# A change to a kernel

A Trainium2 kernel in raw Bass. Each change is traced through the code before it is run; then its result is given, and at the end why.

## The inputs

From the reference program:

~~~python
kernel_name = 'mk_conv_attn_hybrid_d2_conv_nchw256_r2_608108'
~~~

The reference program's inputs, by name, type and shape:

~~~text
x: float32 [8, 128, 32, 32]
L0_conv_wq: float32 [16, 128]
L0_conv_bq: float32 [16]
L0_conv_wk: float32 [16, 128]
L0_conv_bk: float32 [16]
L0_conv_wv: float32 [128, 128]
L0_conv_bv: float32 [128]
L1_attn_g_in_w: float32 [384, 128]
L1_attn_g_in_b: float32 [384]
L1_attn_g_out_w: float32 [128, 128]
L1_attn_g_out_b: float32 [128]
L1_attn_t_in_w: float32 [384, 128]
L1_attn_t_in_b: float32 [384]
L1_attn_t_out_w: float32 [128, 128]
L1_attn_t_out_b: float32 [128]
L1_attn_fus_w1: float32 [256, 256]
L1_attn_fus_b1: float32 [256]
L1_attn_fus_w2: float32 [128, 256]
L1_attn_fus_b2: float32 [128]
L1_attn_ffn_w1: float32 [256, 128]
L1_attn_ffn_b1: float32 [256]
L1_attn_ffn_w2: float32 [128, 256]
L1_attn_ffn_b2: float32 [128]
L1_attn_gn_g: float32 [128]
L1_attn_gn_b: float32 [128]
L1_attn_fn_g: float32 [128]
L1_attn_fn_b: float32 [128]
L1_ffn_gate_w: float32 [128, 8]
L1_ffn_gate_b: float32 [8]
L1_ffn_w1: float32 [8, 128, 512]
L1_ffn_b1: float32 [8, 512]
L1_ffn_w2: float32 [8, 512, 128]
L1_ffn_b2: float32 [8, 128]
~~~

## The kernel

This version passes the check below. Parts that the changes do not touch are left out, as marked.

~~~python
from contextlib import ExitStack
import numpy as np
import concourse.bass as bass
from concourse import mybir
F32 = mybir.dt.float32
BF16 = mybir.dt.bfloat16
U32 = mybir.dt.uint32
ALU = mybir.AluOpType
ACT = mybir.ActivationFunctionType
AX = mybir.AxisListType
P = 128
B = 8
N = 1024
C = 128
NT = N // P
HT = NT // 2
HN = N // 2
D = 16
HEADS = C // D
# ... lines 20 to 32 left out
KROWS = TERMS * D
# ... lines 34 to 37 left out
CAP = (5 * B * N) // (4 * E)
CT = CAP // P
FF = 512
FC = FF // P
# ... lines 42 to 46 left out
ONEHOT_STEP = 6
ROUTE_STEPS = 23
NORM_STEPS = 5
# ... lines 50 to 76 stand in the diff
    [("o_tokens", q, h) for q in range(QUADS) for h in range(2)]
    + [("o_channels", w, h) for w in range(2) for h in range(2)]
    + [u for h in range(2) for u in [("fuse1", 0, h), ("fuse1", 1, h), ("fuse2", h)]]
# ... lines 80 to 82 left out
TAIL_TURN = {u: n for n, u in enumerate(TAIL_USES)}
TAIL_COUNT = (B - 1) * (len(TAIL_USES) + 2) + 2
# ... lines 85 to 87 left out
END_TURN = {u: n for n, u in enumerate(END_USES)}
# ... lines 89 to 91 left out
PARTS = {
    "score_tile": [("pe", 0.22, 0.22), ("act", 0.54, 0.1)],
    "pv_group": [("pe", 1.0, 0.25)],
    "weights": [("sp", 3.0, 15.0), ("pe", 8.0, 0.2), ("dve", 8.0, 0.2), ("act", 0.1, 0.2)],
# ... lines 96 to 99 left out
    "load_x": [("sp", 0.4, 9.0)],
    "x_tokens": [("pe", 0.5, 0.3), ("act", 0.55, 0.1)],
    "conv_qk": [("pe", 0.9, 0.3), ("act", 1.25, 0.1)],
    "split": [("dve", 1.3, 0.2), ("act", 1.0, 0.2)],
    "split_low0": [("dve", 1.3, 0.2), ("sp", 0.4, 4.5)],
    "split_low": [("dve", 1.3, 0.2), ("sp", 1.3, 4.5)],
    "conv_stacks": [("sp", 5.5, 2.5)],
    "conv_v": [("pe", 0.87, 0.3), ("dve", 0.6, 0.1)],
    "conv_max": [("pe", 0.22, 0.22), ("dve", 0.6, 0.1)],
    "conv_guard": [("dve", 1.2, 0.1), ("pe", 0.1, 0.3), ("act", 0.3, 0.2), ("sp", 2.1, 2.5)],
    "conv_exp": [("pe", 0.22, 0.22), ("act", 0.54, 0.1)],
    "conv_pv": [("pe", 1.85, 0.25), ("dve", 0.5, 0.1)],
    "a_channels": [("pe", 0.45, 0.3), ("act", 0.54, 0.1)],
# ... lines 113 to 120 stand in the diff
    "recall": [("sp", 0.9, 8.5)],
    "bias": [("pool", 4.9, 0.2)],
    "local_dot": [("sp", 0.9, 6.0), ("pool", 3.6, 0.2)],
# ... lines 124 to 165 left out
EARLIER = {"head": 0.0, "maxima": 5.0, "scores": 0.0, "tail": 0.0, "local": 1.0}
# ... lines 167 to 173 left out
class Steps:
    def __init__(self):
        self.steps = []
        self.found = {}
        self.uses = {}
        self.keep_from = None
        self.keeps_on = False
    def add(self, chain, ahead, step, *before, banks=None, at=0.0):
        n = len(self.steps)
        deps = [(self.found[x], None) for x in before if x in self.found]
        held = None
        if banks:
            name, count = banks
            uses = self.uses.setdefault(name, [])
            if len(uses) >= count:
                held = uses[-count]
# ... lines 190 to 195 stand in the diff
        for n, (chain, ahead, step, deps, held, from_) in enumerate(self.steps):
            for k, (engine, time, arrives) in enumerate(PARTS[step[0]]):
                b = set()
                if k:
                    b.add(len(parts) - 1)
# ... lines 201 to 206 left out
                last_in[chain, engine] = len(parts)
                if engine == "pe":
                    part_of[n, "read"] = len(parts) + (1 if k + 1 < len(PARTS[step[0]]) else 0)
                part_of[n, "end"] = len(parts)
                parts.append((engine, time + BESIDES[engine], arrives, (ahead, step)))
                early.append(EARLIER.get(chain, 0.0))
                ready.append(from_)
                before.append(b)
        way = [0.0] * len(parts)
        for k in reversed(range(len(parts))):
            way[k] += parts[k][1] + parts[k][2]
            for b in before[k]:
                way[b] = max(way[b], way[k])
        done, free, orders = {}, {}, {}
        opens, left = [[] for _ in parts], [len(b) for b in before]
        for k, b in enumerate(before):
            for x in b:
                opens[x].append(k)
        todo = [k for k in range(len(parts)) if not left[k]]
        while todo:
            at = {}
            for k in todo:
                at[k] = max([free.get(parts[k][0], 0.0), ready[k]] + [done[b] for b in before[k]])
            first = min(at.values())
            k = min((k for k in at if at[k] <= first + TOGETHER), key=lambda k: (-way[k] - early[k], k))
            engine, time, arrives, step = parts[k]
            gap = at[k] - free.get(engine, 0.0)
            if engine == "pe" and self.keeps_on and step[1][0].startswith("end_") and gap > KEEP_OVER:
                orders[engine].append((step[0], ("end_keep_on", int(gap * KEEP_SHARE / KEEP_TAKES))))
# ... lines 236 to 238 left out
            orders.setdefault(engine, []).append(step)
            todo.remove(k)
            for x in opens[k]:
                left[x] -= 1
                if not left[x]:
                    todo.append(x)
# ... lines 245 to 265 stand in the diff
    s.add("head", a, ("stats_t", h), (a, ("conv_pv", HT * h + HT - 1)))
    s.add("head", a, ("norm_t", h), (a, ("stats_t", h)), (a - 1, ("keep",)))
def conv_half(s, a, h, ps=HEAD_PS):
    for j in range(NT):
        conv_exp(s, a, h, j, ps, (a, ("conv_pv", HT - 1)))
    for i in range(HT * h, HT * h + HT):
        conv_pv(s, a, i, ps)
    conv_norm(s, a, h)
def first_conv(s, a, ps):
    for use in FIRST_CONV:
        if use[0] == "conv_exp":
            conv_exp(s, a, use[1], use[2], ps)
        else:
            conv_pv(s, a, use[1], ps)
            if use[1] % HT == HT - 1:
                conv_norm(s, a, use[1] // HT)
def head_b(s, a, ps=HEAD_PS):
    s.add("head", a, ("keep",), (a, ("norm_t", 1)))
    for h in range(2):
# ... lines 285 to 295 stand in the diff
              (a, ("query_stacks", quad, t // (TILES // 2))), banks=MAX_PS)
    s.add("maxima", a, ("guard", quad), (a, ("max_tile", quad, TILES - 1)), banks=MAX_PS)
    s.add("maxima", a, ("guard_rows", quad), (a, ("guard", quad)),
          (a, ("guard_rows", 0)) if quad else (a - 1, ("guard_rows", 1)))
def scores(s, a, quad):
# ... lines 301 to 307 left out
    for n in range(TILES):
        s.add("scores", a, ("score_tile", quad, n), (a, ("guard_rows", quad)), (a, ("pv_group", quad, n // QH - 2)),
              banks=SCORE_PS)
# ... lines 311 to 313 left out
def local_attention(s, a):
    for g in range(NT // 2):
        s.add("local", a, ("local_dot", g), (a, ("local_out", g - 1)) if g else (a - 1, ("local_out", NT // 2 - 1)),
              (a, ("local_qkv", NT - 2)), (a, ("local_qkv", NT - 1)))
# ... lines 318 to 320 left out
def tail_a(s, a):
    for q in range(QUADS):
        for h in range(2):
            s.add("tail", a, ("o_tokens", q, h), (a, ("o_copy", q, h)), banks=TAIL_PS)
    s.add("tail", a, ("recall",), (a, ("keep",)), (a - 1, ("store_t2",)))
# ... lines 326 to 365 left out
def values(s, a):
    for h in range(2):
        s.add("tail", a, ("global_v", h), (a, ("a_channels", 1)), (a - 1, ("pv_group", 1, GROUPS - 1)), banks=TAIL_PS)
def end_of_half(s, a, h):
    chain, ps = f"end{h}", (f"end{h}", 2)
    def add(name, *args, ps=None, before=()):
        s.add(chain, a, ("end_" + name, h, *args), *before, banks=ps)
# ... lines 373 to 399 left out
def all_steps():
    s = Steps()
    s.add("x", 0, ("load_x",))
    s.add("x", 0, ("weights",))
    head_a(s, 0, EARLY_PS)
    s.add("x", 1, ("load_x",), (0, ("conv_v", 1)))
    first_conv(s, 0, EARLY_PS)
    head_b(s, 0, EARLY_PS)
    stacks(s, 0, 0)
    stacks(s, 0, 1)
    values(s, 0)
    head_a(s, 1, EARLY_PS)
    conv_half(s, 1, 0, EARLY_PS)
    maxima(s, 0, 0)
    for a in range(B):
        if a + 2 < B:
            s.add("x", a + 2, ("load_x",), (a + 1, ("conv_v", 1)))
        if a:
            tail_a(s, a - 1)
            tail_b(s, a - 1)
        local_attention(s, a)
        maxima(s, a, 1)
        if a + 1 < B:
            conv_half(s, a + 1, 1)
            head_b(s, a + 1)
        scores(s, a, 0)
        scores(s, a, 1)
        if a + 1 < B:
            stacks(s, a + 1, 0)
            maxima(s, a + 1, 0)
            stacks(s, a + 1, 1)
            values(s, a + 1)
        if a + 2 < B:
            head_a(s, a + 2)
            conv_half(s, a + 2, 0)
    s.add("tail", B - 1, ("recall",), (B - 1, ("keep",)), (B - 2, ("store_t2",)))
    s.add("tail", B - 1, ("bias",), (B - 1, ("recall",)))
# ... lines 437 to 443 stand in the diff
    x_b = x.rearrange("b c h w -> b c (h w)")
    out_b = out.rearrange("b c h w -> b c (h w)")
    parts_d = nc.dram_tensor("parts_d", [B, 3, 2 * D, N], BF16).ap()
    gparts_d = nc.dram_tensor("gparts_d", [B, 2, HEADS, 3, D, N], BF16).ap()
    kv_d = nc.dram_tensor("kv_d", [B, N + 2 * PAD, 2 * C], F32)
    kv_a = kv_d.ap()
    ql_d = nc.dram_tensor("ql_d", [B, N, C], F32).ap()
    kept_d = nc.dram_tensor("kept_d", [B, 2, P, NT, C], F32).ap()
    t2_d = nc.dram_tensor("t2_d", [B * N, C], F32).ap()
    rows_d = nc.dram_tensor("rows_d", [E * CAP, ROW], F32).ap()
    ctx = ExitStack()
    with ctx:
        def sb(name, shape, dt=F32):
            return ctx.enter_context(nc.sbuf_tensor(name, shape, dt))
        def sem(name):
            return ctx.enter_context(nc.semaphore(name))
        bank = [ctx.enter_context(nc.psum_tensor(f"bank{i}", [P, HN], F32)) for i in range(8)]
        early_ps = [bank[k] for k in EARLY_BANKS]
# ... lines 462 to 475 left out
        cqkT = sb("cqkT", [P, 2 * D])
# ... lines 477 to 493 left out
        x_cm = sb("x_cm", [P, N])
        split_x = sb("split_x", [P, N])
        parts = sb("parts", [P, 3, N], BF16)
        cq_stack = sb("cq_stack", [P, N], BF16)
        ck_stack = sb("ck_stack", [P, N], BF16)
        cprob = sb("cprob", [P, NT, HN])
        cv_tok = sb("cv_tok", [P, NT, C + 1])
        t_tok = sb("t_tok", [P, NT, C])
        a_tok = sb("a_tok", [P, NT, C])
# ... lines 503 to 563 left out
        w1_e = [m[:, 0:FF] for m in (x_cm, split_x)]
        w2_e = [m[:, FF:2 * FF].rearrange("p (f c) -> p f c", c=C) for m in (x_cm, split_x)]
# ... lines 566 to 568 left out
        odd_e = hid[:, :, :].rearrange("p a b -> p (a b)")[:, 0:3 * HN].rearrange("p (k n) -> p k n", k=3).bitcast(U32)
# ... lines 570 to 572 left out
        end_tanh = [[cprob[:, 2 * h + m, :] for m in range(2)] for h in range(2)]
        end_half = [[cprob[:, 4 + 2 * h + m, :] for m in range(2)] for h in range(2)]
        end_grecip = [sb(f"end_grecip{h}", [P, HT, QH]) for h in range(2)]
        end_mv = [sb(f"end_mv{h}", [P, HT, 2]) for h in range(2)]
        nat = cprob[:, :, :].rearrange("p a b -> p (a b)")
        fin_tok = [m[:, HT * h:HT * h + HT, :] for m in (a_tok, t_old) for h in range(2)]
        fin_cm = [hid[:, k, h * HN:(h + 1) * HN] for k in range(2) for h in range(2)]
# ... lines 580 to 588 left out
        x_in = sem("x_in")
        kept = sem("kept")
        recalled = sem("recalled")
        head_full = sem("head_full")
        head_free = [sem(f"head_free{k}") for k in range(len(EARLY_BANKS))]
        split_step = sem("split_step")
        split_out = sem("split_out")
        gsplit_out = sem("gsplit_out")
        cstacks_in = sem("cstacks_in")
        cguard_step = sem("cguard_step")
        cguard_in = sem("cguard_in")
        cpv_made = sem("cpv_made")
        crecip_made = sem("crecip_made")
# ... lines 602 to 677 left out
        fin_made = [sem(f"fin_made{k}") for k in range(ENDS)]
        fin_out = [sem(f"fin_out{k}") for k in range(ENDS)]
        def after(eng, s, count):
# ... lines 681 to 693 stand in the diff
            return early_ps[k], head_full
        def head_filled(eng, b, use):
            after(eng, head_full, head_turn(b, use) + 1)
# ... lines 697 to 702 left out
            after(eng, head_free[k], n + 1)
        def key_slot(b, quad):
            return k_stack[(QUADS * b + quad) % KEY_SLOTS]
# ... lines 706 to 711 stand in the diff
            if isinstance(b, int) and b == 0 and h == 1:
                return prob[:, :, :, :].rearrange("p a b c -> p (a b) c")
            return cprob[:, :, :]
        def tail_done(eng, b, use):
            after(eng, tail_free, tail_count(b, use) + 1)
        def tail_count(b, use):
            if use[0] == "global_v":
                return (0 if isinstance(b, int) and b == 0 else (b - 1) * (TAIL_TURNS + 2) + 2) + use[1]
# ... lines 720 to 726 left out
        def end_read_once(eng, h, *use):
            n = END_TURN[use]
            eng.wait_ge(end_free[h][n % 2], sum(END_READERS[n % 2:n:2]) + 1)
# ... lines 730 to 736 stand in the diff
        BIAS_ROWS = ["conv", "gq", "gk", "go", "to", "fus0", "fus1", "ffn0", "ffn1"]
        COL = {n: i for i, n in enumerate(BIAS_ROWS)}
        NAT = [("cqk", None, 2 * D), ("cv", wv, P), ("bias", None, len(BIAS_ROWS))]
# ... lines 740 to 759 left out
        TARGET["bias"] = cols[:, 0:len(BIAS_ROWS)]
# ... lines 761 to 765 left out
        def _(sp):
            def n_at(i, rows_=P, first=0):
                return nat[first:first + rows_, i * C:(i + 1) * C]
# ... lines 769 to 792 left out
            loads += [(gn_cols[:, k:k + 1], v.rearrange("(c a) -> c a", a=1)) for k, v in enumerate((gn_g, gn_b))]
            assert len(loads) == WEIGHT_LOADS, len(loads)
            assert first_loads == FIRST_LOADS, first_loads
            sp.dma_start(x_cm[:, :], x_b[0]).then_inc(x_in, 16)
            for dst, src in loads[:FIRST_LOADS]:
                sp.dma_start(dst, src).then_inc(first_in, 16)
            def weights(b):
                for dst, src in loads[FIRST_LOADS:]:
                    sp.dma_start(dst, src).then_inc(weights_in, 16)
            def zero_scratch():
                sp.wait_ge(consts_made, 1)
                for n in range(B):
# ... lines 805 to 809 left out
            def load_x(b):
                if isinstance(b, int) and b == 0:
                    return
                head_filled(sp, b - 1, ("conv_v", 1))
                sp.dma_start(x_cm[:, :], x_b[b]).then_inc(x_in, 16)
            def keep(b):
                after(sp, a_made, (b + 1) * 2)
                sp.dma_start(kept_d[b, 0], t_tok[:, :, :]).then_inc(kept, 16)
                sp.dma_start(kept_d[b, 1], a_tok[:, :, :]).then_inc(kept, 16)
            def recall(b):
                after(sp, kept, (b + 1) * 32)
                sp.dma_start(t_old[:, :, :], kept_d[b, 0]).then_inc(recalled, 16)
                sp.dma_start(a_old[:, :, :], kept_d[b, 1]).then_inc(recalled, 16)
# ... lines 823 to 832 stand in the diff
                after(sp, split_out, b * 16 + 16)
                for r in range(TERMS):
                    sp.dma_start(cq_stack[D * r:D * r + D, :], parts_d[b, Q_PART[r], 0:D, :])\
                      .then_inc(cstacks_in, 16)
                    sp.dma_start(ck_stack[D * r:D * r + D, :], parts_d[b, K_PART[r], D:2 * D, :])\
                      .then_inc(cstacks_in, 16)
                if isinstance(b, int) and b == 0:
                    zero_scratch()
            def conv_guard(b):
                head_done(sp, b, ("conv_guard",))
# ... lines 843 to 845 left out
            def local_qkv(b, i):
                head_done(sp, b, ("local_qkv", i))
# ... lines 848 to 850 left out
            def stack_runs(b, w, st, quad, n, in_sem):
                src = gparts_d[b, w].rearrange("h s d n -> (s d) h n")
                for r, part, k in RUNS[w]:
                    sp.dma_start(st[D * r:D * (r + k), :, n],
                                 src[D * part:D * (part + k), quad * QH:(quad + 1) * QH, n]).then_inc(in_sem, 16)
            def query_stacks(b, quad, h):
                if b:
                    after(sp, score_full, (b - 1) * 2 * TILES + quad * TILES + TILES // 2 * (h + 1))
                after(sp, gsplit_out, b * 96 + 48)
                stack_runs(b, 0, q_stack[quad], quad, slice(h * HN, (h + 1) * HN), queries_in[quad][h])
            def key_stacks(b, quad):
                after(sp, score_full, (2 * b + quad - KEY_SLOTS + 1) * TILES)
                after(sp, gsplit_out, b * 96 + 96)
                stack_runs(b, 1, key_slot(b, quad), quad, slice(0, N), keys_in[quad])
            def guard_rows(b, quad):
                after(sp, max_free, b * 2 * (TILES + 1) + (quad + 1) * (TILES + 1))
                for s in range(3):
                    dst = q_stack[quad][KROWS + s:KROWS + s + 1, :, :].rearrange("a h (t p) -> a (h t) p", p=P)
                    sp.dma_start(dst, gneg_rows[s * QH * NT:(s + 1) * QH * NT, :]).then_inc(guard_in[quad], 16)
            def local_dot(b, g):
                if not (isinstance(b, int) and b == 0 and g == 0):
# ... lines 872 to 889 left out
            walk("sp", dict(end_store=end_store, load_x=load_x, weights=weights, keep=keep, recall=recall, split_low=split_low, split_low0=split_low0, conv_stacks=conv_stacks,
                          conv_guard=conv_guard, local_qkv=local_qkv, key_stacks=key_stacks, query_stacks=query_stacks,
# ... lines 892 to 911 left out
            sp.wait_ge(rows_out, B * NT * 16)
# ... lines 913 to 925 left out
        def _(pool):
# ... lines 927 to 971 left out
            def factors(st, m, scale, shift, stats_sem, free_sem, step_sem, made_sem, n, used):
# ... lines 973 to 990 left out
                tt(shift, m[:, 0, :], scale, ALU.mult).then_inc(made_sem, 1)
# ... lines 992 to 1020 left out
            def bias(b):
# ... lines 1022 to 1070 left out
            pool.wait_ge(t2_out, (B - 1) * 16)
            pool.wait_ge(end_t2_out, 2 * 16)
            for e in range(E):
                for i in range(CT):
                    if i * P % HN == 0:
                        pool.wait_ge(ey_made[i * P // HN], e + 1)
# ... lines 1077 to 1080 left out
        def _(pe):
# ... lines 1082 to 1094 left out
            def weights(b):
# ... lines 1096 to 1100 left out
                for k, w in enumerate("gt"):
                    mm(bank[6 + k][:, 0:2 * C], nat[:, WO[w] * C:(WO[w] + 1) * C], f1T[k], start=True, stop=True)\
                        .then_inc(weights_filled, 1)
                for m in range(2):
                    for k, name in enumerate(("go", "to")):
# ... lines 1106 to 1109 left out
            def x_tokens(b, h):
                ps, full = head_fill(pe, b, ("x_tokens", h))
                after(pe, x_in, (b + 1) * 16)
                for i in range(HT):
                    last = turn(ps[:, i * C:(i + 1) * C], x_cm[:, (HT * h + i) * P:(HT * h + i + 1) * P])
                last.then_inc(full, 1)
            def conv_qk(b, h):
                ps, full = head_fill(pe, b, ("conv_qk", h))
                mm(ps[0:2 * D, :], cqkT[:, :], x_cm[:, h * HN:(h + 1) * HN], start=True, stop=True).then_inc(full, 1)
            def conv_v(b, h):
                ps, full = head_fill(pe, b, ("conv_v", h))
                for i in range(HT):
                    last = mm(ps[:, i * C:(i + 1) * C], x_cm[:, (HT * h + i) * P:(HT * h + i + 1) * P], cvw[:, :],
                              start=True, stop=True)
                last.then_inc(full, 1)
            def conv_max(b, t):
                ps, full = head_fill(pe, b, ("conv_max", t))
# ... lines 1127 to 1129 left out
                mm(ps[:, :], cq_stack[0:KROWS, i * P:(i + 1) * P], ck_stack[0:KROWS, j * HN:(j + 1) * HN],
                   start=True, stop=True).then_inc(full, 1)
            def conv_guard(b):
                ps, full = head_fill(pe, b, ("conv_guard",))
                if isinstance(b, int) and b == 0:
# ... lines 1135 to 1138 left out
            def conv_exp(b, h, j):
                ps, full = head_fill(pe, b, ("conv_exp", h, j))
                if h == 0 and j == 0:
                    after(pe, cguard_in, (b + 1) * 48)
                mm(ps[:, :], ck_stack[0:KM, j * P:(j + 1) * P], cq_stack[0:KM, h * HN:(h + 1) * HN],
                   start=True, stop=True).then_inc(full, 1)
            def conv_pv(b, i):
                ps, full = head_fill(pe, b, ("conv_pv", i))
                if i % HT == 0:
                    head_done(pe, b, ("conv_exp", i // HT, NT - 1))
# ... lines 1149 to 1152 left out
            def a_channels(b, h):
# ... lines 1154 to 1158 left out
            def global_qk(b, w, h):
                ps, full = head_fill(pe, b, ("global_qk", w, h))
                head_done(pe, b, ("a_channels", h))
                mm(ps[:, :], gT[:, w, :], a_cm[:, h * HN:(h + 1) * HN], start=True, stop=True).then_inc(full, 1)
            def local_qkv(b, i):
# ... lines 1164 to 1180 left out
            def max_tile(b, quad, n):
# ... lines 1182 to 1187 left out
                mm(max_ps[max_bank(n)][:, :], q_stack[quad][0:KROWS, h, i * P:(i + 1) * P],
                   key_slot(b, quad)[0:KROWS, h, j * HN:(j + 1) * HN], start=True, stop=True).then_inc(max_full, 1)
# ... lines 1190 to 1194 left out
            def score_tile(b, quad, n):
# ... lines 1196 to 1204 left out
                mm(score_ps[n % 2][:, :], key_slot(b, quad)[0:KM, h, j * P:(j + 1) * P],
                   q_stack[quad][0:KM, h, half * HN:(half + 1) * HN], start=True, stop=True).then_inc(score_full, 1)
# ... lines 1207 to 1281 left out
            def end_fill(h, *use):
# ... lines 1283 to 1287 left out
                else:
                    pe.wait_ge(max_free, B * 2 * (TILES + 1))
# ... lines 1290 to 1362 left out
            walk("pe", dict(end_keep_on=end_keep_on, end_o_tokens=end_o_tokens, end_o_channels=end_o_channels, end_fuse1=end_fuse1,
                          end_fuse2=end_fuse2, end_x1_channels=end_x1_channels, end_ffn1=end_ffn1, end_ffn2=end_ffn2,
                          end_n2_channels=end_n2_channels, end_logits=end_logits, end_ranks=end_ranks, weights=weights, x_tokens=x_tokens, conv_qk=conv_qk, conv_v=conv_v, conv_max=conv_max,
                          conv_guard=conv_guard, conv_exp=conv_exp, conv_pv=conv_pv, a_channels=a_channels,
                          global_qk=global_qk, local_qkv=local_qkv, global_v=global_v, max_tile=max_tile,
# ... lines 1368 to 1414 left out
            with pe.Fori(0, 2 * B // ENDS) as r:
# ... lines 1416 to 1422 left out
        def _(act):
            def to(dst, src, **kw):
                return nc.scalar.activation(dst, src, ACT.Identity if kw else ACT.Copy, **kw)
            act.wait_ge(ident_made, 2)
            to(warm[:, :], ident[:, 0:1])
            act.wait_ge(weights_used, FIRST)
            def weights(b):
                act.wait_ge(weights_used, len(NAT) + 5)
            def x_tokens(b, h):
                ps, free = head_read(act, b, ("x_tokens", h))
                if h == 0 and not (isinstance(b, int) and b == 0):
                    after(act, kept, b * 32)
                to(t_tok[:, HT * h:HT * h + HT, :], ps[:, :].rearrange("p (t c) -> p t c", c=C))\
# ... lines 1436 to 1448 stand in the diff
            def global_qk(b, w, h):
                if w == 0:
                    split_load(b, ("global_qk", w, h), 1, h, C, hcols[:, 0:1], 0.25)
                else:
                    split_load(b, ("global_qk", w, h), 2, h, C, cols[:, COL["gk"]:COL["gk"] + 1], 1.0)
            def conv_guard(b):
                ps, free = head_read(act, b, ("conv_guard",))
                after(act, cguard_in, b * 48)
                to(cneg_rows[:, :], ps[:, :].bitcast(BF16)[0:3 * NT, 0:P]).then_inc(free, 1)
            def conv_exp(b, h, j):
# ... lines 1459 to 1464 stand in the diff
                if h == 0 and not (isinstance(b, int) and b == 0):
                    tail_done(act, b - 1, ("global_v", 1))
                to(a_cm[:, h * HN:(h + 1) * HN], ps[:, :]).then_inc(free, 1)
# ... lines 1468 to 1474 stand in the diff
                return last
            def half(h):
                return slice(HT * h, HT * h + HT)
            def norm_t(b, h):
                if h == 0:
                    after(act, kept, b * 32)
                after(act, norm_rstd, b * 2 + h + 1)
                normalise(a_tok[:, half(h), :], t_tok[:, half(h), :], rstd, shift).then_inc(a_made, 1)
# ... lines 1483 to 1489 left out
            def norm_t2(b, h):
                if h == 0 and not (isinstance(b, int) and b == 0):
                    after(act, rows_out, b * NT * 16)
                tail_normalise(b, 4 + h, x1[:, half(h), :], rows[:, half(h), :])
            def score_tile(b, quad, n):
                after(act, score_full, b * 2 * TILES + quad * TILES + n + 1)
                g, h = n // QH, n % QH
                if h == 0 and not (isinstance(b, int) and b == 0 and quad == 0 and g < 2):
                    after(act, pv_made, b * 2 * GROUPS + quad * GROUPS + g - 1)
                nc.scalar.activation(prob[:, g % 2, h, :], score_ps[n % 2][:, :], ACT.Exp).then_inc(exp_made, 1)
            def o_copy(b, quad, h):
                after(act, pv_made, b * 2 * GROUPS + quad * GROUPS + (h + 1) * NT)
                if not (isinstance(b, int) and b == 0):
                    tail_done(act, b - 1, ("o_tokens", quad, h))
                to(o_raw[:, quad, h, :], o_ps[:, :]).then_inc(o_copied, 1)
            def local_max(b, g):
                after(act, local_step, b * 28 + 7 * g + 4)
                nc.scalar.activation(ls[:, :, :, :], ls[:, :, :, :], ACT.Exp, scale=float(1.0 / np.sqrt(LD)))\
# ... lines 1508 to 1510 left out
            def o_channels(b, w, h):
                tail_wait(b, ("o_channels", w, h))
                to(y_cm[:, w, h * HN:(h + 1) * HN], tail_ps[:, :]).then_inc(tail_free, 1)
            def silu(b, use, count, bias):
# ... lines 1515 to 1518 left out
                to(half_t[:, :], tail_ps[:, :], bias=bias, scale=0.5).then_inc(tail_free, 1)
# ... lines 1520 to 1527 left out
            def n2_channels(b, h):
                tail_wait(b, ("n2_channels", h))
                to(y_cm[:, 1, h * HN:(h + 1) * HN], tail_ps[:, :]).then_inc(tail_free, 1)
# ... lines 1531 to 1533 left out
            def end_o_channels(b, h, w):
                ps, free = end_filled(act, h, "o_channels", w)
                tail_done(act, b - 1, ("logits",) if w else ("ffn1", 1, 1))
                to(y_cm[:, w, h * HN:(h + 1) * HN], ps[:, :]).then_inc(free, 1)
            def end_tanh_of(h, use, m, bias):
                ps, free = end_filled(act, h, use, m)
                nc.scalar.activation(end_tanh[h][m], ps[:, :], ACT.Tanh, bias=bias, scale=0.5).then_inc(free, 1)
# ... lines 1541 to 1550 left out
            def end_n2_channels(b, h):
                ps, free = end_filled(act, h, "n2_channels")
                to(y_cm[:, 1, h * HN:(h + 1) * HN], ps[:, :]).then_inc(free, 1)
# ... lines 1554 to 1557 left out
            walk("act", dict(end_o_channels=end_o_channels, end_fuse1=end_fuse1, end_x1_channels=end_x1_channels,
                           end_ffn1=end_ffn1, end_n2_channels=end_n2_channels, end_ranks=end_ranks, weights=weights, split=split, norm_t=norm_t, norm_u=norm_u, norm_v=norm_v, norm_t2=norm_t2,
                           x_tokens=x_tokens, conv_qk=conv_qk, conv_guard=conv_guard, conv_exp=conv_exp,
                           a_channels=a_channels, global_qk=global_qk, score_tile=score_tile, o_copy=o_copy,
                           local_max=local_max, o_channels=o_channels, fuse1=fuse1, x1_channels=x1_channels, ffn1=ffn1,
                           n2_channels=n2_channels, ranks=ranks))
            def expert_columns(e):
                if e:
                    act.wait_ge(eh_full, e * FC * 3)
                for c, (lo, n) in enumerate(XT_CHUNKS):
                    act.wait_ge(ext_full, e * 3 + c + 1)
                    to(x_e[:, lo:lo + n], bank[c % 2][:, 0:n]).then_inc(ext_free, 1)
            def expert_hidden(e):
                for f in range(FC):
                    for c, (lo, n) in enumerate(XT_CHUNKS):
# ... lines 1573 to 1576 left out
                        nc.scalar.activation(hid_e[f][:, lo:lo + n], bank[2 + u % 4][:, 0:n], ACT.Relu,
                                             bias=b1c[:, e * FC + f:e * FC + f + 1]).then_inc(eh_free, 1)
# ... lines 1579 to 1583 left out
            with act.Fori(0, 2 * B // ENDS) as r:
                for k in range(ENDS):
                    act.wait_ge(fin_full[k], r + 1)
                    act.wait_ge(fin_out[k], r * 16)
                    to(fin_cm[k], bank[k][:, :]).then_inc(fin_made[k], 1)
                    act.wait_ge(fin_made[k], r + 1)
                    act.dma_start(out_b[r * (ENDS // 2) + k // 2, :, k % 2 * HN:(k % 2 + 1) * HN], fin_cm[k])\
                       .then_inc(fin_out[k], 16)
            for k in range(ENDS):
                act.wait_ge(fin_out[k], 2 * B // ENDS * 16)
        @block.vector
        def _(dve):
# ... lines 1596 to 1602 left out
            def weights(b):
# ... lines 1604 to 1606 left out
                for k, w in enumerate((fgT, flT)):
# ... lines 1608 to 1618 left out
                v.tensor_scalar(hcols[:, 1:3], hcols[:, 5:7], 0.5, None, ALU.mult).then_inc(weights_used, 1)
            def split(b, w):
                r = slice(0, 2 * D if w == 0 else C)
# ... lines 1622 to 1632 stand in the diff
                ps, free = head_read(dve, b, ("conv_v", h))
                v.tensor_tensor(cv_tok[:, HT * h:HT * h + HT, 0:C], ps[:, :].rearrange("p (t c) -> p t c", c=C),
                                bc[:, BC["bv"], None, :].to_broadcast([P, HT, C]), ALU.add)\
                    .then_inc(free, 1)
            def conv_max(b, t):
                ps, free = head_read(dve, b, ("conv_max", t))
                v.tensor_reduce(cmax[:, t // 2, t % 2:t % 2 + 1], ps[:, :], AX.X, ALU.max)\
                    .then_inc(free, 1)
            def neg_parts(maxima, neg, rest, parts_, step, n):
                v.tensor_reduce(neg, maxima, AX.X, ALU.max, negate=True).then_inc(step, 1)
                after(dve, step, n + 1)
                v.tensor_copy(parts_[:, 0, :], neg).then_inc(step, 1)
                after(dve, step, n + 2)
                v.tensor_tensor(rest, neg, parts_[:, 0, :], ALU.subtract).then_inc(step, 1)
                after(dve, step, n + 3)
                v.tensor_copy(parts_[:, 1, :], rest).then_inc(step, 1)
                after(dve, step, n + 4)
                v.tensor_tensor(rest, rest, parts_[:, 1, :], ALU.subtract).then_inc(step, 1)
                after(dve, step, n + 5)
                v.tensor_copy(parts_[:, 2, :], rest).then_inc(step, 1)
            def conv_guard(b):
                head_done(dve, b, ("conv_max", 2 * NT - 1))
                if isinstance(b, int) and b == 0:
                    dve.wait_ge(consts_made, 2)
                neg_parts(cmax[:, :, :], cneg[:, :], crest[:, :], cneg_parts, cguard_step, b * 6)
            def conv_pv(b, i):
                ps, free = head_read(dve, b, ("conv_pv", i))
                v.reciprocal(crecip[:, i:i + 1], ps[:, C:C + 1]).then_inc(crecip_made, 1)
                after(dve, crecip_made, b * NT + i + 1)
                if i == 0:
                    head_done(dve, b, ("x_tokens", 1))
# ... lines 1664 to 1673 left out
            def local_qkv(b, i):
# ... lines 1675 to 1680 left out
            def global_v(b, h):
# ... lines 1682 to 1684 left out
                v.tensor_tensor(v_tok[:, HT * h:HT * h + HT, :, 0:D],
                                tail_ps[:, :].rearrange("p (t h d) -> p t h d", h=HEADS, d=D),
                                bc[:, BC["gv"], :].rearrange("p (h d) -> p h d", d=D)[:, None, :, :]
                                .to_broadcast([P, HT, HEADS, D]), ALU.add).then_inc(tail_free, 1)
# ... lines 1689 to 1708 left out
            def o_tokens(b, quad, h):
# ... lines 1710 to 1712 left out
                v.reciprocal(grecip[:, :, :], ps[:, :, :, D]).then_inc(grecip_made, 1)
# ... lines 1714 to 1717 left out
            def local_max(b, g):
# ... lines 1719 to 1730 left out
                v.tensor_tensor(ls[:, :, :, :], ls[:, :, :, :], lmx[:, :, None, :].to_broadcast([P, 2, WIN, LH]),
                                ALU.subtract).then_inc(local_step, 1)
# ... lines 1733 to 1828 left out
            def end_o_tokens(b, h, quad):
                ps, free = end_filled(dve, h, "o_tokens", quad)
                ps = ps[:, :].rearrange("p (t h c) -> p t h c", h=QH, c=CG)
                v.reciprocal(end_grecip[h][:, :, :], ps[:, :, :, D]).then_inc(end_recip[h], 1)
                dve.wait_ge(end_recip[h], quad + 1)
                v.tensor_tensor(og_tok[:, HT * h:HT * h + HT, quad, :, :], ps[:, :, :, 0:D],
                                end_grecip[h][:, :, :, None].to_broadcast([P, HT, QH, D]), ALU.mult).then_inc(free, 1)
            def end_silu(h, use, m, bias, n):
# ... lines 1837 to 1841 left out
                v.tensor_scalar(end_half[h][m], ps[:, :], 0.5, bias, ALU.mult, ALU.add).then_inc(free, 1)
# ... lines 1843 to 2008 left out
~~~

## The check

Each version is built for the chip and then run in the instruction-level simulator with its race detector on. The run must end, and the outputs must be finite and agree with the reference within bounds. A version can fail by a data race, a semaphore race, a deadlock, NaN or inf, wrong values, a read of memory that it has not written, or a refusal by the build. The simulator fills memory that was never written with NaN and refuses most reads of bytes that still belong to an earlier tile.

## Change 1, to the kernel above

~~~diff
--- before.py
+++ after.py
@@ -50,27 +50,10 @@
 SCRATCH_LOADS = 2 * B + E * CT // NT
 XT_CHUNKS = [(0, 512), (512, 512), (1024, 256)]
 MASKED = -1.0e30
-LOCAL_AFTER = [range(0, 2), range(2, NT)]
-HEAD_USES = (
-    [("conv_qk", h) for h in range(2)] + [("x_tokens", h) for h in range(2)]
-    + [("conv_v", h) for h in range(2)] + [("conv_max", t) for t in range(2 * NT)] + [("conv_guard",)]
-    + [u for h in range(2) for u in
-       [("conv_exp", h, j) for j in range(NT)] + [("conv_pv", i) for i in range(HT * h, HT * h + HT)]]
-    + [("a_channels", h) for h in range(2)]
-    + [u for w in range(2) for u in
-       [("global_qk", w, h) for h in range(2)] + [("local_qkv", i) for i in LOCAL_AFTER[w]]]
-)
-HEAD_TURN = {u: n for n, u in enumerate(HEAD_USES)}
-HEAD_TURNS = len(HEAD_USES)
 FIRST_CONV = ([("conv_exp", 0, j) for j in range(NT)]
               + [u for i in range(HT) for u in (("conv_exp", 1, 2 * i), ("conv_exp", 1, 2 * i + 1), ("conv_pv", i))]
               + [("conv_pv", i) for i in range(HT, NT)])
-FIRST_HEAD_TURN = dict(HEAD_TURN)
-FIRST_HEAD_TURN.update({u: HEAD_TURN["conv_exp", 0, 0] + n for n, u in enumerate(FIRST_CONV)})
-assert sorted(FIRST_HEAD_TURN.values()) == list(range(HEAD_TURNS))
 EARLY_BANKS = [0, 4, 5]
-EARLY_USES = HEAD_TURNS + HEAD_TURN["conv_pv", HT - 1] + 1
-EARLY_ON = [len(range(k, EARLY_USES, len(EARLY_BANKS))) for k in range(len(EARLY_BANKS))]
 ENDS = 4
 MAX_BANKS = 3
 TAIL_USES = (
@@ -113,8 +96,8 @@
     "keep": [("sp", 1.0, 4.0)],
     "global_qk": [("pe", 0.88, 0.3), ("act", 1.2, 0.1)],
     "local_qkv": [("pe", 0.65, 0.3), ("dve", 0.5, 0.2), ("sp", 0.9, 2.5)],
-    "key_stacks": [("sp", 1.4, 8.0)],
-    "query_stacks": [("sp", 1.4, 6.0)],
+    "key_stacks": [("sp", 1.4, 5.2)],
+    "query_stacks": [("sp", 1.4, 3.2)],
     "global_v": [("pe", 0.88, 0.3), ("dve", 0.6, 0.1)],
     "o_tokens": [("pe", 0.46, 0.3), ("dve", 0.65, 0.1)],
     "o_channels": [("pe", 0.45, 0.3), ("act", 0.54, 0.1)],
@@ -190,6 +173,8 @@
             uses.append(n)
         self.steps.append((chain, ahead, step, deps, held, at))
         self.found[ahead, step] = n
+    def turns(self, banks):
+        return {(self.steps[n][1], self.steps[n][2]): k for k, n in enumerate(self.uses[banks])}
     def plan(self):
         parts, before = [], []
         part_of, last_in, early, ready = {}, {}, [], []
@@ -245,21 +230,30 @@
         return orders
 HEAD_PS, EARLY_PS = ("head", 1), ("head", len(EARLY_BANKS))
 TAIL_PS, MAX_PS, SCORE_PS = ("tail", 1), ("max", 3), ("score", 2)
+def split_of(s, a, w, low, after):
+    s.add("split", a, ("split", w), (a, after))
+    s.add("split", a, low, (a, ("split", w)))
 def head_a(s, a, ps=HEAD_PS):
     for h in range(2):
-        s.add("head", a, ("conv_qk", h), (a, ("load_x",)), (a - 1, ("split_low", 2)), banks=ps)
-    s.add("head", a, ("split", 0), (a, ("conv_qk", 1)))
-    s.add("head", a, ("split_low0",), (a, ("split", 0)))
-    s.add("head", a, ("conv_stacks",), (a, ("split_low0",)))
+        s.add("head", a, ("conv_qk", h), (a, ("load_x",)), (a - 1, ("keep",)), banks=ps)
+    split_of(s, a, 0, ("split_low0",), ("conv_qk", 1))
+    s.add("split", a, ("conv_stacks",), (a, ("split_low0",)), (a - 1, ("conv_exp", 1, NT - 1)))
     for h in range(2):
         s.add("head", a, ("x_tokens", h), (a, ("load_x",)), (a - 1, ("keep",)), banks=ps)
     for h in range(2):
         s.add("head", a, ("conv_v", h), banks=ps)
+    if a:
+        local_rows(s, a - 1, ps)
     for t in range(2 * NT):
         s.add("head", a, ("conv_max", t), (a, ("conv_stacks",)), banks=ps)
     s.add("head", a, ("conv_guard",), (a, ("conv_max", 2 * NT - 1)), banks=ps)
+def local_rows(s, a, ps):
+    for i in range(NT):
+        s.add("head", a, ("local_qkv", i), (a, ("a_channels", 1)),
+              (a, ("local_qkv", i - 2)) if i >= 2 else (a - 1, ("local_qkv", i + NT - 2)), banks=ps)
 def conv_exp(s, a, h, j, ps, *before):
-    s.add("head", a, ("conv_exp", h, j), (a, ("conv_guard",)), (a, ("weights",)), *before, banks=ps)
+    s.add("head", a, ("conv_exp", h, j), (a, ("conv_guard",)), (a, ("weights",)), (a - 1, ("split_low", 1)),
+          *before, banks=ps)
 def conv_pv(s, a, i, ps):
     s.add("head", a, ("conv_pv", i), (a, ("conv_exp", i // HT, NT - 1)), banks=ps)
 def conv_norm(s, a, h):
@@ -285,11 +279,11 @@
         s.add("head", a, ("a_channels", h), (a, ("norm_t", h)), (a - 1, ("global_v", 1)), banks=ps)
     for w in range(2):
         for h in range(2):
-            s.add("head", a, ("global_qk", w, h), (a, ("a_channels", h)), (a, ("split_low", 1) if w else ("split_low0",)), banks=ps)
-        s.add("head", a, ("split", 1 + w), (a, ("global_qk", w, 1)))
-        s.add("head", a, ("split_low", 1 + w), (a, ("split", 1 + w)))
-        for i in LOCAL_AFTER[w]:
-            s.add("head", a, ("local_qkv", i), (a, ("a_channels", 1)), (a, ("local_qkv", i - 2)), banks=ps)
+            s.add("head", a, ("global_qk", w, h), (a, ("a_channels", h)),
+                  *([(a - 1, ("split_low", 2)), (a, ("split_low0",))] if w else []), banks=ps)
+        split_of(s, a, 1 + w, ("split_low", 1 + w), ("global_qk", w, 1))
+    if a == B - 1:
+        local_rows(s, a, ps)
 def maxima(s, a, quad):
     for t in range(TILES):
         s.add("maxima", a, ("max_tile", quad, t), (a, ("key_stacks", quad)),
@@ -437,7 +431,7 @@
     for h in range(2):
         end_of_half(s, B - 1, h)
     s.keep_from = (B - 1, ("pv_group", 1, GROUPS - 1))
-    return s.plan()
+    return s.plan(), s.turns("head")
 def hybrid_kernel(nc, x, wq, bq, wk, bk, wv, bv, g_in_w, g_in_b, g_out_w, g_out_b, t_in_w, t_in_b, t_out_w,
                   t_out_b, fus_w1, fus_b1, fus_w2, fus_b2, ffn_w1, ffn_b1, ffn_w2, ffn_b2, gn_g, gn_b, fn_g,
                   fn_b, gate_w, gate_b, w1, b1, w2, b2, out):
@@ -681,13 +675,12 @@
             if not isinstance(count, int) or count > 0:
                 eng.wait_ge(s, count)
         def head_turn(b, use):
-            first = isinstance(b, int) and b == 0
-            return b * HEAD_TURNS + (FIRST_HEAD_TURN if first else HEAD_TURN)[use]
+            return head_turns[b, use]
         def head_seat(b, use):
             n = head_turn(b, use)
-            if isinstance(n, int) and n < EARLY_USES:
+            if n < EARLY_USES:
                 return n % len(EARLY_BANKS), n // len(EARLY_BANKS)
-            return 0, b * HEAD_TURNS + (HEAD_TURN[use] - sum(EARLY_ON[1:]))
+            return 0, n - sum(EARLY_ON[1:])
         def head_fill(pe, b, use):
             k, n = head_seat(b, use)
             after(pe, head_free[k], n)
@@ -706,6 +699,14 @@
         def max_at(n):
             half, m = n // (TILES // 2), n % (TILES // 2)
             return m // NT, HT * half + m % NT // 2, m % 2
+        flat = cprob[:, :, :].rearrange("p a b -> p (a b)")
+        def split_home(b, w):
+            if w == 1:
+                return flat[:, 0:3 * HN].bitcast(BF16).rearrange("p (s n) -> p s n", s=3), flat[:, 3 * HN:5 * HN]
+            if w == 0 and b:
+                return (flat[:, 5 * HN:8 * HN].bitcast(BF16).rearrange("p (s n) -> p s n", s=3),
+                        a_tok[:, :, :].rearrange("p t c -> p (t c)"))
+            return parts[:, :, :], split_x[:, :]
         def part_at(w, s):
             return 2 - s if w == 2 else s
         def conv_prob(b, h):
@@ -730,7 +731,9 @@
         def end_done(eng, h, *use):
             n = END_TURN[use]
             eng.wait_ge(end_free[h][n % 2], sum(END_READERS[n % 2:n + 1:2]))
-        orders = all_steps()
+        orders, head_turns = all_steps()
+        EARLY_USES = head_turns[1, ("conv_pv", HT - 1)] + 1
+        EARLY_ON = [len(range(k, EARLY_USES, len(EARLY_BANKS))) for k in range(len(EARLY_BANKS))]
         def walk(name_, steps):
             for b, (name, *args) in orders[name_]:
                 steps[name](b, *args)
@@ -823,10 +826,10 @@
             def split_low(b, w):
                 after(sp, split_step, b * 9 + 3 * w + 3)
                 for s in range(3):
-                    sp.dma_start(gparts_d[b, w - 1, :, s], parts[:, s, :]).then_inc(gsplit_out, 16)
+                    sp.dma_start(gparts_d[b, w - 1, :, s], split_home(b, w)[0][:, s, :]).then_inc(gsplit_out, 16)
             def split_low0(b):
                 after(sp, split_step, b * 9 + 3)
-                sp.dma_start(parts_d[b].rearrange("s c n -> c s n"), parts[0:2 * D, :, :]).then_inc(split_out, 16)
+                sp.dma_start(parts_d[b].rearrange("s c n -> c s n"), split_home(b, 0)[0][0:2 * D]).then_inc(split_out, 16)
             def conv_stacks(b):
                 if not (isinstance(b, int) and b == 0):
                     head_filled(sp, b - 1, ("conv_exp", 1, NT - 1))
@@ -1436,13 +1439,15 @@
                     .then_inc(free, 1)
             def split_load(b, use, w, h, rows_, bias, scale):
                 ps, free = head_read(act, b, use)
-                if h == 0:
-                    if w:
-                        after(act, split_out, b * 16 + 16)
-                    after(act, gsplit_out, b * 96 + 48 * max(w - 1, 0))
+                if h == 0 and w == 0:
+                    after(act, kept, b * 32)
+                if h == 0 and w == 2:
+                    after(act, split_out, 16)
+                    after(act, gsplit_out, b * 96)
                 n = slice(h * HN, (h + 1) * HN)
-                to(parts[0:rows_, part_at(w, 0), n], ps[0:rows_, :], bias=bias, scale=scale)
-                to(split_x[0:rows_, n], ps[0:rows_, :], bias=bias, scale=scale)\
+                parts_, rest = split_home(b, w)
+                to(parts_[0:rows_, part_at(w, 0), n], ps[0:rows_, :], bias=bias, scale=scale)
+                to(rest[0:rows_, n], ps[0:rows_, :], bias=bias, scale=scale)\
                     .then_inc(free, 1)
             def conv_qk(b, h):
                 split_load(b, ("conv_qk", h), 0, h, 2 * D, cols[0:2 * D, COL["conv"]:COL["conv"] + 1], 1.0)
@@ -1459,6 +1464,8 @@
                 ps, free = head_read(act, b, ("conv_exp", h, j))
                 if j == 0 and not (isinstance(b, int) and b == 0):
                     head_filled(act, b - 1 if h == 0 else b, ("conv_pv", NT - 1 if h == 0 else HT - 1))
+                    if h == 0:
+                        after(act, gsplit_out, (b - 1) * 96 + 48)
                 nc.scalar.activation(conv_prob(b, h)[:, j, :], ps[:, :], ACT.Exp).then_inc(free, 1)
             def a_channels(b, h):
                 ps, free = head_read(act, b, ("a_channels", h))
@@ -1468,7 +1475,8 @@
             def split(b, w):
                 r = slice(0, 2 * D if w == 0 else C)
                 after(act, split_step, b * 9 + 3 * w + 1)
-                to(parts[r, part_at(w, 1), :], split_x[r, :]).then_inc(split_step, 1)
+                parts_, rest = split_home(b, w)
+                to(parts_[r, part_at(w, 1), :], rest[r, :]).then_inc(split_step, 1)
             def normalise(dst, src, scale, shift_):
                 for i in range(HT):
                     last = to(dst[:, i, 0:C], src[:, i, :], scale=scale[:, i:i + 1], bias=shift_[:, i:i + 1])
@@ -1622,11 +1630,14 @@
                 uses = [("conv_qk",), ("global_qk", 0), ("global_qk", 1)][w]
                 head_done(dve, b, (*uses, 1))
                 n = b * 9 + 3 * w
-                v.tensor_tensor(split_x[r, :], split_x[r, :], parts[r, part_at(w, 0), :], ALU.subtract).then_inc(split_step, 1)
+                parts_, rest = split_home(b, w)
+                v.tensor_tensor(rest[r, :], rest[r, :], parts_[r, part_at(w, 0), :], ALU.subtract).then_inc(split_step, 1)
             def split_low(b, w):
                 r = slice(0, 2 * D if w == 0 else C)
                 after(dve, split_step, b * 9 + 3 * w + 2)
-                v.tensor_tensor(parts[r, part_at(w, 2), :], split_x[r, :], parts[r, part_at(w, 1), :], ALU.subtract).then_inc(split_step, 1)
+                parts_, rest = split_home(b, w)
+                v.tensor_tensor(parts_[r, part_at(w, 2), :], rest[r, :], parts_[r, part_at(w, 1), :], ALU.subtract)\
+                    .then_inc(split_step, 1)
             def split_low0(b):
                 split_low(b, 0)
             def conv_v(b, h):
~~~

### Trace

1. The diff, hunk by hunk.
   - The hand-written `HEAD_USES`, `HEAD_TURN`, `FIRST_HEAD_TURN`, `EARLY_USES` and `EARLY_ON` go. Head turns now come from `s.turns("head")`, the order of `s.add(..., banks=("head", n))`.
   - The `PARTS` times of `key_stacks` and `query_stacks` shrink (planner only).
   - `head_a` takes `local_rows(s, a - 1, ps)` after `conv_v`. `split` and `conv_stacks` move to chain "split". Edges change in `conv_qk`, `conv_exp` and `global_qk`.
   - `split_home` places the w=1 split in `cprob` columns 0 to 5*HN, and w=0 with b>0 in `cprob` 5*HN to 8*HN plus `a_tok`. Otherwise `parts` and `split_x` are used.
   - ACT waits in `split_load` and `conv_exp` change. DVE and SP use the new homes.

2. Turn numbers. `turns` enumerates `self.uses["head"]`, keyed (ahead, step). Both `HEAD_PS` and `EARLY_PS` carry the name "head", so one list results.
   Add order: head_a(0) gives 2+2+2+16+1 = 23 uses (NT=8). first_conv(0) gives 16+8 = 24, so 47. head_b(0) gives a_channels 2 and global_qk 4, so 53; its local rows are not added, since a=0. head_a(1) gives conv_qk 2, x_tokens 2, conv_v 2, local_qkv of 0 (8), conv_max 16, guard 1: 31, so 84. conv_half(1,0) gives 8 exp and 4 pv, so 96.
   `EARLY_USES` = turn of (1, conv_pv 3) + 1 = 96, consistent with the uses planned with `EARLY_PS`. Every use after that takes bank 0.

3. Seat after the early part. `EARLY_ON` for 96 uses over 3 banks is [32,32,32]. Turn 96 gives seat 0, n = 96-64 = 32, and bank 0 has had exactly 32 earlier uses (turns 0, 3, ... 93). `head_free[0]` therefore counts on without a gap. Counts for banks 4 and 5 end at 32. If other code waits for their end before the banks become `score_ps`, it names `EARLY_ON` (lines 697 to 702 and beyond are left out), and that stays defined in the enclosing function.

4. Are `EARLY_USES` and `EARLY_ON` read at module level anywhere after the removal? The printed reads are in `head_seat`, a closure; both are assigned as locals of `hybrid_kernel` before `walk` runs. `head_turn` reads `head_turns`, assigned on the same line as `orders`. Unprinted uses before line 730 inside functions would resolve too. Every printed use has b as an int from the plan, so keys exist; b=-1 is never asked, because `load_x` returns at 0 and `conv_stacks` and ACT's `conv_exp` guard b=0.

5. Does PE fill, and do ACT and DVE read, in turn order? `held` gives the planner only the dependency on the use `count` back, with PE fill on its "read" part. With one bank the fill of turn n follows the read of n-1, so PE order is turn order. With three banks in the early part, turn n depends on n-3 only; PE might plan n+1 before n. `head_full` is one semaphore counted by turn, so PE order matters. The lines 201 to 206 with `last_in[chain, engine]` keep one chain in order on one engine: head uses all stay in chain "head". The `split` steps that left it are not head uses. PE order therefore equals turn order.

6. The consumers: one bank's `head_free` increments must come in turn order. Bank k's turn n+3 fill waits for `head_free[k]` at n's count, so they cannot swap. This closes.

7. `split_step` counting. Each split uses three steps, b*9+3w+1..3, made by DVE, ACT, DVE. Is w=0 of batch b+1 always after w=2 of batch b? All splits sit in chain "split", so DVE and ACT order follow: (b,0),(b,1),(b,2),(b+1,0). DVE `split` carries `n = b*9+3*w`, and its subtract increments the semaphore; no wait on n is printed. Could DVE's first subtract of split w+1 overtake ACT's middle step of split w? On DVE, `split_low` of w precedes it and waits for b*9+3w+2, so the value counts up on one path. DVE issue of that subtract and the next are consecutive, but DVE is strict FIFO and both increments come from one engine. This closes.

8. Home w=1: `flat[:, 0:3*HN]` bf16 gives [P, 3, 1024], since 3*512 fp32 = 3072 bf16 = 3*1024. The rest is [P, 1024] at 3*HN to 5*HN. Home w=0: 5*HN to 8*HN, and cprob is 8*512 = 4096 columns, so the end is exact. Engines write bf16 in SBUF, legal. `a_tok` is [P, 8, 128], 1024 columns, flat. Shapes close.

9. Writer of home 1 at batch b: ACT `split_load(b, ..., 1, ...)` in global_qk(b,0,h). Who last used `cprob`? conv_exp(b,1) writes it (b>0), read by PE conv_pv(b,4..7). global_qk follows a_channels, which follows norm_t(b,1), which waits on `norm_rstd` after the stats of the conv_pv results. ACT's own `head_read` of global_qk waits on `head_full` at a turn later than conv_pv(b,7), and PE matmuls complete in program order, as the Trainium skill states in its TensorE page. The reads of cprob are done. For b=0, conv_prob(0,0) is cprob and its readers are conv_pv(0,0..3), also earlier. This closes.

10. Home 1's next overwriter: conv_exp(b+1,0,0) on ACT writes `cprob[:, 0, :]`. The bytes are read by SP's split_low(b,1) DMA, three transfers. The new wait is `after(act, gsplit_out, (b - 1) * 96 + 48)` with b the new batch. gsplit_out gets 48 per split_low; may split_low(b-1,2)'s DMAs fill the 48 early? Value (b-1)*96+48 could be met by increments of w=2 while w=1's transfers are still in flight: DMA completion is not FIFO per issuing engine, and the DMA page warns of exactly this sharing. So is w=2's DMA issue ordered after w=1's completion?

11. ACT split_load w=2 at h=0 waits formerly `gsplit_out, b*96 + 48*max(w-1,0)` = b*96+48, which made w=2 wait for w=1's DMAs. On `gsplit_out` it now waits only `after(act, gsplit_out, b * 96)`. For b=0 count 0 is skipped. So split(b,2) no longer waits for split_low(b,1)'s DMAs. SP issues split_low(b,1) then split_low(b,2) on one queue with possibly overlapping flight, both incrementing `gsplit_out`.

12. Any other order between them? SP between the two may execute `query_stacks`, which waits gsplit_out ≥ b*96+48. If SP executed query_stacks(b,0,·) before split_low(b,2), SP itself would wait for w=1's completion first and close it. In all_steps, `stacks` is added after head_b, and the plan picks SP order by priority: `way` and readiness. split_low 2 is ready once its split's DVE step is done. After split_low 1, arrival 4.5 later the query_stacks become ready; split 2 needs global_qk(1) (0.88+0.3 and 1.2 on ACT each half), then DVE 1.3, ACT 1.0, DVE 1.3. In steady state that chain is roughly 5 or more after w=1's, so query_stacks might well come between. To follow it: after w=1's last DVE part, split(b,2) costs 1.3+0.2+1.0+0.2+1.3+0.2 = 4.2 in `PARTS` units, if global_qk(b,1,·) is already in. split_low(b,1)'s SP part takes 1.3 and arrives 4.5 later, 5.8 in all. So SP's split_low(b,2) is planned ahead of query_stacks(b), which needs that arrival. For b≥1 query_stacks also waits for `score_full` of batch b-1, which makes it later still. The two groups of three DMAs then stand in SP's order with nothing but `split_step` waits between them.

13. With real numbers, b=0: `gsplit_out` starts at 0; split_low(0,1) may add 48 and split_low(0,2) another 48, all six possibly in flight. query_stacks(0,0,0) waits for 48. Partial engine increments of w=2's DMAs can fill that count while a w=1 transfer is unfinished, and the stack load then reads `gparts_d[0, 0]` before it is written. The same holds for ACT in conv_exp(1,0,0), waiting for 48 before overwriting `cprob`. The Trainium skill's DMA page says that completion is not FIFO per issuing engine and that, when two DMAs in flight share one semaphore, a wait for the first's count can pass on the other's early increments. key_stacks' wait for 96 is a full total and is sound.

14. Remaining places. Home 0 for b≥1: conv_qk(b) writes cprob and `a_tok`; PE reads of both from batch b-1 lie on earlier head turns, and keep's DMA is closed by `after(act, kept, b * 32)`. conv_exp(b,0) overwrites cprob 5*HN onward only after conv_max, hence after conv_stacks waited for `split_out` at b*16+16. norm_t(b,h) rewrites its half of `a_tok` after that half's conv_pv, long after DVE's split_low. `parts` for w=2 is reused once `gsplit_out` reaches b*96, a total, and at b=0 once `split_out` is 16. These close.

15. local_qkv(b) now runs in batch b+1's head, reading `a_cm`. a_channels(b+1) overwrites it after a later head turn, so PE has finished. Its store waits are in left-out lines. Every new wait has a planner edge: keep(a-1), split_low(a-1,1), split_low(a-1,2), split_low0; no cycle is seen.

16. Weighing: buffers, turns and shapes close. The open fault is the removed `b*96+48` wait at w=2, which had kept split_low(b,1) and split_low(b,2) apart on `gsplit_out`; the waits for b*96+48 can now be met by either group. The forecast is a semaphore race on `gsplit_out`, first at batch 0, with some doubt since the exact SP order comes from the planner.

Verdict before the run: it fails with a semaphore race (chance of passing: 35 in 100).

### Result

The version failed with a data race.

~~~text
RaceCondition: Single-core race (core 0)
READ(x_cm) without proper synchronization with prior op WRITE(x_cm) that updates x_in to 32, but this READ only waited on x_in >= 16. The prior op is SDMA packets on HWDGE queue of SP (qSPDynamicHW) engines 0,1,2,3,4,5,6,7,8,9,10,11,12,13,14,15 (#88 on engine 0).
Prior Instruction I-144 :  SP DMACopy wait:S[head_full]>=6 out=[dt.float32@x_cm_set:[[1024, 128], [1, 1024]]] in=[dt.float32@in_x_dram_set+131072:[[1024, 128], [1, 1024]]] queue=qSPDynamicHW mode=Copy oob_is_err=True cce_op=AluOpType.bypass single_packet=False ant_dge_precooked=True  update:S[x_in]+=16
Current Instruction I-3198 :  PE Matmult wait:S[head_free2]>=17 out=[dt.float32@bank5_set:[[512, 32], [1, 512]]] in=[dt.float32@x_cm_set:[[1024, 128], [1, 512]], dt.float32@cqkT_set:[[32, 128], [1, 32]]] start_tensor_calc=True stop_tensor_calc=True tile_size=(128, 32) tile_position=(0, 0)  update:S[head_full]++1
~~~

## Trying a fix

I-3198 is PE's `conv_qk(1, 0)`: its wait `head_free2 >= 17` is turn 2 + 3*17 = 53. It reads `x_cm`, which load I-144 fills while raising `x_in` to 32; PE has waited only for 16. `head_full >= 6` merely starts the load. `conv_qk` has no `x_in` wait; `x_tokens` waits two turns later. Formerly waits that came before PE's bank was freed likely covered it: later SP DMAs had to complete first. ACT's `split_out` and `b * 96 + 48` waits in `split_load` changed. PE must wait for `(b + 1) * 16` before the first read, whatever the plan. The same removal left `gsplit_out` groups unseparated, as steps 12 and 13 say. An SP wait in `split_low` for all earlier groups mends that without joining the homes again.

~~~diff
--- before.py
+++ after.py
@@ -826,4 +826,5 @@
             def split_low(b, w):
                 after(sp, split_step, b * 9 + 3 * w + 3)
+                after(sp, gsplit_out, b * 96 + 48 * (w - 1))
                 for s in range(3):
                     sp.dma_start(gparts_d[b, w - 1, :, s], split_home(b, w)[0][:, s, :]).then_inc(gsplit_out, 16)
@@ -1119,4 +1120,5 @@
             def conv_qk(b, h):
                 ps, full = head_fill(pe, b, ("conv_qk", h))
+                after(pe, x_in, (b + 1) * 16)
                 mm(ps[0:2 * D, :], cqkT[:, :], x_cm[:, h * HN:(h + 1) * HN], start=True, stop=True).then_inc(full, 1)
             def conv_v(b, h):
~~~

Both reads of `x_cm` in `conv_qk` now follow the full load, and the next load starts only after `conv_v`, so `x_in` stays unambiguous. The plan already puts `load_x` ahead of `conv_qk`. The added `gsplit_out` counts are 0, 48, 96, 144 and so on, all from groups earlier in SP order, so no cycle arises. The remaining risk is another ordering that the old waits supplied by accident, above all around `cprob`, `a_tok` or left-out local rows. Chance of passing: 73 in 100.

The patched version passed the check.

The run confirms the `x_in` wait in `conv_qk`; the patched version was not run on a chip. The patch cures the reported fault. No run tested the `gsplit_out` wait alone, so its need is not proven. It gives up overlap between the split groups' DMAs and can hold other SP work. What covered the load before, and that each group comes earlier in SP order, rest on left-out lines. No other printed place shows the same slip.

## Why change 1 failed

The Trainium skill's DMA page decides the case: only the completion semaphore's full count shows landed data. Before the change, local rows 2 to 7 stood behind `global_qk(0, 1, 0)`, whose ACT step waited for later SP DMAs. The change moves all local rows behind batch 1's `conv_v`, so the fill of turn 53 waits only for the read of turn 50, `global_qk(0, 0, 1)`, whose ACT step has no DMA wait. The old `b * 96 + 48` wait stood at what is now turn 51, so putting it back would not order turn 53. Which DMA covered the load before is not shown: the split's DMAs lead with 8 heads, so they may use only 8 engines. A chip could read stale `x_cm`, though the load is issued early; not run.

The trace in hindsight. No step visited `x_in`. Step 15 examined planner edges ("Every new wait has a planner edge") without asking which reads had lost a semaphore order; an edge such as `(a, ("load_x",))` only plans. Step 2 had already counted the 53 uses. Setting the two printed bodies side by side, `x_tokens` and `conv_qk`, would have shown the unprotected read.

Step 11 did find the removed ACT wait, but followed it only to the counting of `gsplit_out`, not to what else it ordered. The sharing fault of steps 10 to 13 follows from the code and the DMA page if SP issues both groups with no `gsplit_out` wait between them; that order comes from the planner and is not printed, and no run shows the fault: the patched version adds an SP wait in `split_low` against it together with the `x_in` wait, and neither was run alone.

Step 14 calls the count `b * 96` a total without support. `split_low(b, 1)` can also raise `gsplit_out` before ACT's wait at w=2, so for b >= 1 the wait is sound if SP waited for `b * 96` before it issued that group, or issued the group only after ACT's wait. The patch makes SP wait for it; before it, this hung on the unprinted order.

To carry over. When a change reorders steps or removes a wait, check for each moved step that reads a DMA's destination whether it waits on that DMA's semaphore itself or leaned on the removed order; a planner edge is no wait.
